# A change to a kernel

A Trainium2 kernel in Tile for eight cores. Each change is traced through the code before it is run; then its result is given, and at the end why.

## The inputs

From the reference program:

~~~python
kernel_name = 'mk_vit_tower_d1_tok_img1024_r4_b313bd'
~~~

The reference program's inputs, by name, type and shape, before any split over the cores:

~~~text
x: bfloat16 [16, 256, 256, 1]
L0_tok_Wa: bfloat16 [1024, 1]
L0_tok_ba: bfloat16 [1]
L0_tok_Wd1: bfloat16 [3072, 3]
L0_tok_bd1: bfloat16 [3]
L0_tok_Wd2: bfloat16 [12288, 3]
L0_tok_bd2: bfloat16 [3]
L0_tok_Wd3: bfloat16 [49152, 3]
L0_tok_bd3: bfloat16 [3]
L0_attn_Wq: bfloat16 [16, 16, 256]
L0_attn_bq: bfloat16 [16, 16]
L0_attn_Wk: bfloat16 [16, 16, 256]
L0_attn_bk: bfloat16 [16, 16]
L0_attn_Wv: bfloat16 [16, 16, 256]
L0_attn_bv: bfloat16 [16, 16]
L0_ffn_router_w1: bfloat16 [256, 128]
L0_ffn_router_w2: bfloat16 [128, 16]
L0_ffn_w1: bfloat16 [16, 256, 512]
L0_ffn_w2: bfloat16 [16, 256, 512]
L0_ffn_w3: bfloat16 [16, 512, 256]
~~~

## The kernel

This version passes the check below. Lines that stand in the diff are not repeated here, as marked.

~~~python
import numpy as np
import ml_dtypes
import concourse.tile as tile
import concourse.bass as bass
from concourse import mybir
from concourse.kernels.custom_comms.mesh import tile_mesh_allgather_device
F32 = mybir.dt.float32
BF = mybir.dt.bfloat16
F16 = mybir.dt.float16
AF = mybir.ActivationFunctionType
ALU = mybir.AluOpType
AX = mybir.AxisListType.X
PSUM = bass.MemoryType.PSUM
def input_shard_spec():
    return {"x": (("core_a", "core_b", "hbm"), None, None, None)}
def _haar(n, lev):
    s = 1 << lev
    m = n // s
    lo = np.zeros((m, n))
    hi = np.zeros((m, n))
    for i in range(m):
        lo[i, i * s:(i + 1) * s] = 1.0 / s
        hi[i, i * s:i * s + s // 2] = 1.0 / s
        hi[i, i * s + s // 2:(i + 1) * s] = -1.0 / s
    return np.concatenate([lo, hi], 0)
def _consts():
    f = [_haar(128, l) for l in (1, 2, 3)]
    FT = np.concatenate([a.T for a in f], 1)
    I1 = f[0] * 2
    I2 = np.zeros((128, 256))
    I3 = np.zeros((128, 256))
    for b in range(2):
# ... lines 33 to 58 stand in the diff
    V, S, G, T = nc.vector, nc.scalar, nc.gpsimd, nc.tensor
    NI = 2
    c16n, cbn, c32n = _consts()
    d16 = nc.inline_tensor(c16n, name="c16")
    dbf = nc.inline_tensor(cbn, name="cbf")
# ... lines 64 to 122 stand in the diff
        nc.sync.dma_start(out=rw2[:], in_=ins["L0_ffn_router_w2"][:, :])
        w1 = [sb.tile([128, 2, 2, 512], BF, name=f"w1_{p}") for p in range(8)]
        w2 = [sb.tile([128, 2, 2, 512], BF, name=f"w2_{p}") for p in range(8)]
        w3 = [sb.tile([128, 2, 4, 256], BF, name=f"w3_{p}") for p in range(8)]
        for p in range(8):
            for e in range(2):
                nc.sync.dma_start(out=w1[p][:, e], in_=ins["L0_ffn_w1"][2 * p + e].rearrange("(k q) f -> q k f", q=128))
                nc.sync.dma_start(out=w2[p][:, e], in_=ins["L0_ffn_w2"][2 * p + e].rearrange("(k q) f -> q k f", q=128))
                nc.sync.dma_start(out=w3[p][:, e], in_=ins["L0_ffn_w3"][2 * p + e].rearrange("(k q) f -> q k f", q=128))
        FT = c16[:, 0:224]
        I1 = c16[:, 224:352]
# ... lines 134 to 157 stand in the diff
                src = pt[:, 0:512]
                if n == 2:
# ... lines 160 to 168 stand in the diff
            G.memset(X3[i][:], 0.0)
            G.memset(X3g[i][:], 0.0)
        w4 = [sb.tile([128, 3, 4], F32, name=f"w4_{i}") for i in range(NI)]
        for i in range(NI):
            V.memset(w4[i][:], 0.0)
        va = [sb.tile([128, 2, 16, 17], F16, name=f"va{i}") for i in range(NI)]
        mx = [sb.tile([128, 2, 4, 4, 32], F16, name=f"mx{i}") for i in range(NI)]
        for i in range(NI):
            G.memset(va[i][:, :, :, 16:17], 1.0)
            G.memset(mx[i][:], 0.0)
        def ln(i, tag, src_sb, src):
            st = wk.tile([128, 2, 6], F32, name="st", tag=f"st{i}")
            mv = wk.tile([128, 2, 2], F32, name="mv", tag=f"mv{i}")
            rs = wk.tile([128, 2], F32, name="rs", tag=f"rs{i}")
            nm = wk.tile([128, 2], F32, name="nm", tag=f"nm{i}")
            for s in range(2):
                V.bn_stats(out=st[:, s], in_=src[:, s])
                V.bn_aggr(out=mv[:, s], in_=st[:, s])
            ve = wk.tile([128, 2], F32, name="ve", tag=f"ve{i}")
            V.tensor_scalar(out=ve[:], in0=mv[:, :, 1], scalar1=1e-5, scalar2=None, op0=ALU.add)
            G.tensor_tensor(out=rs[:], in0=ve[:], in1=nhalf[:, 0:2], op=ALU.pow)
            V.scalar_tensor_tensor(out=nm[:], in0=mv[:, :, 0], scalar=-1.0, in1=rs[:], op0=ALU.mult, op1=ALU.mult)
            xn = wk.tile([128, 2, 256], F16, name="xn", tag=f"xn{i}", bufs=1)
# ... lines 192 to 254 stand in the diff
            V.reciprocal(out=s3[:], in_=s3[:])
            V.tensor_tensor(out=w4[i][:, :, 1:4], in0=E3, in1=s3[:].unsqueeze(2).broadcast_to([128, 3, 3]), op=ALU.mult)
            V.tensor_scalar(out=w4[i][:, 2, 0:1], in0=w4[i][:, 2, 0:1], scalar1=0.5, scalar2=0.5, op0=ALU.mult, op1=ALU.add)
            tm = tk.tile([128, 3, 4], F32, name="tm", tag="tm")
            V.tensor_tensor(out=tm[:], in0=w4[i][:], in1=cm, op=ALU.mult)
            g = tk.tile([128, 3, 2], F32, name="g", tag="g")
            V.tensor_tensor(out=g[:], in0=tm[:, :, 1:3], in1=tm[:, :, 0:4:3], op=ALU.add)
            X1g = tk.tile([128, 2, 2, 128], F16, name="X1g", tag="X1g")
            X2g = tk.tile([128, 2, 64], F16, name="X2g", tag="X2g")
            for h in range(2):
                V.tensor_scalar(out=X1g[:].rearrange("p b c (h j) -> p (b c) h j", h=2)[:, :, h], in0=X1[:].rearrange("p b c (h j) -> p (b c) h j", h=2)[:, :, h],
                                scalar1=g[:, 0, h:h + 1], scalar2=None, op0=ALU.mult)
                V.tensor_scalar(out=X2g[:].rearrange("p c (h j) -> p c h j", h=2)[:, :, h], in0=X2[:].rearrange("p c (h j) -> p c h j", h=2)[:, :, h],
# ... lines 268 to 285 stand in the diff
                for c in range(2):
                    T.matmul(o[:, c * 128:c * 128 + 128], lhsT=U1[:, c, b], rhs=I1, start=False, stop=False, skip_group_check=True)
                T.matmul(o, lhsT=U2[:, 256 + b * 128:384 + b * 128], rhs=I3, start=False, stop=True, skip_group_check=True)
            hs = sb.tile([128, 2, 256], F32, name=f"hs{i}")
# ... lines 290 to 398 stand in the diff
                V.max(out=m8[:, r], in_=src[:])
                V.match_replace(out=wo[:], in_to_replace=m8[:, r], in_values=src[:], imm_value=-3e38)
            sel = wo
            V.tensor_tensor(out=sel[:], in0=wo[:], in1=lg[:], op=ALU.not_equal)
            ng = wk.tile([16, 1], F32, name="ng", tag=f"ng{i}", bufs=1)
            V.tensor_scalar(out=ng[:], in0=m8[:, 0, 0:1], scalar1=-1.0, scalar2=None, op0=ALU.mult)
            E = wk.tile([16, 256], F32, name="Er", tag=f"th{i}", bufs=1)
            Z = wk.tile([16, 2], F32, name="Z", tag=f"Z{i}", bufs=1)
            S.activation(out=E[:], in_=lg[:], func=AF.Exp, bias=ng[:], scale=1.0, accum_out=Z[:, 0:1])
            Em = E
            V.scalar_tensor_tensor(out=Em[:], in0=E[:], scalar=0.5, in1=sel[:], op0=ALU.mult, op1=ALU.mult, accum_out=Z[:, 1:2])
            dn = wk.tile([16, 2], F32, name="dn", tag=f"dn{i}", bufs=1)
            V.tensor_scalar(out=dn[:, 0:1], in0=Z[:, 0:1], scalar1=0.5e-9, scalar2=None, op0=ALU.mult)
            V.scalar_tensor_tensor(out=dn[:, 1:2], in0=Z[:, 1:2], scalar=1.0, in1=dn[:, 0:1], op0=ALU.mult, op1=ALU.add)
            V.reciprocal(out=dn[:, 0:1], in_=dn[:, 1:2])
            wt = wk.tile([16, 256], F16, name="wt", tag=f"wt{i}", bufs=1)
            V.tensor_scalar(out=wt[:], in0=Em[:], scalar1=dn[:, 0:1], scalar2=0.5, op0=ALU.mult, op1=ALU.mult)
            cu = wk.tile([16, 256], F32, name="cu", tag=f"th{i}", bufs=1)
# ... lines 417 to 493 stand in the diff
~~~

## The check

Each version is built for the chip and then run in the instruction-level simulator with its race detector on. The run must end, and the outputs must be finite and agree with the reference within bounds. A version can fail by a data race, a semaphore race, a deadlock, NaN or inf, wrong values, a read of memory that it has not written, or a refusal by the build. The simulator fills memory that was never written with NaN and refuses most reads of bytes that still belong to an earlier tile. Tile gives a tile its slot at its first write; tiles of one tag take their slots in the order in which the code first writes them, while other ready work may be reordered; a deadlock over slots is found when the kernel is built.

## Change 1, to the kernel above

~~~diff
--- before.py
+++ after.py
@@ -33,26 +33,22 @@
         I2[b * 64:(b + 1) * 64, b * 128:(b + 1) * 128] = f[1] * 4
         I3[b * 32:(b + 1) * 32, b * 128:(b + 1) * 128] = f[2] * 8
     ident = np.eye(128)
-    epair = np.zeros((128, 8, 2, 64))
-    for p in range(8):
-        for e2 in range(2):
-            epair[2 * p + e2, p, e2, :] = 1.0
-    c16 = np.concatenate([FT, I1, I2, I3, ident, epair.reshape(128, 1024)], 1).astype(np.float16)
+    iota = np.tile(np.arange(1, 65), (128, 1))
+    c16 = np.concatenate([FT, I1, I2, I3, ident, iota], 1).astype(np.float16)
     q = np.arange(128)
     mask = np.where(q[None, :] > q[:, None], -1e30, 0.0)
     cb = np.concatenate([ident, np.tile(mask, (1, 4)), np.tile(mask.T, (1, 4))], 1).astype(ml_dtypes.bfloat16)
     dm = np.zeros((128, 320))
     for j in range(32):
-        dm[j, j * 3:(j + 1) * 3] = 2.0
-        dm[j, 96 + j * 3:96 + (j + 1) * 3] = 4.0
-        dm[j, 192 + j * 4:192 + (j + 1) * 4] = 8.0
+        for l in range(3):
+            dm[j, l * 96 + j * 3:l * 96 + j * 3 + 3] = 2.0 ** (l + 1)
+        dm[j, 288 + j] = 8.0
     cm = np.zeros((128, 3, 4))
     p = np.arange(128)
     for l, hi in enumerate([p >= 64, (p % 64) >= 32, (p % 32) >= 16]):
         cm[:, l, 1] = cm[:, l, 3] = hi
         cm[:, l, 0] = cm[:, l, 2] = ~hi
-    cidx = (p % 64 + 1)[:, None]
-    c32 = np.concatenate([dm, cm.reshape(128, 12), cidx, np.full((128, 4), -0.5), np.ones((128, 128))], 1).astype(np.float32)
+    c32 = np.concatenate([dm, cm.reshape(128, 12), np.full((128, 4), -0.5), np.ones((128, 128))], 1).astype(np.float32)
     return c16, cb, c32
 def kernel(tc, ins, outs):
     nc = tc.nc
@@ -64,59 +60,64 @@
     d32 = nc.inline_tensor(c32n, name="c32")
     with tc.sbuf_pool(name="sb", bufs=1) as sb, \
             tc.sbuf_pool(name="wk", bufs=2) as wk, \
-            tc.tile_pool(name="ps", bufs=6, space=PSUM) as ps, \
-            tc.tile_pool(name="pa", bufs=1, space=PSUM) as pa:
+            tc.tile_pool(name="ps", bufs=2, space=PSUM) as ps:
         tkc = tc.sbuf_pool(name="tk", bufs=2)
         tk = tkc.__enter__()
-        def bank(dt=F32):
-            return ps.tile([128, 512 if dt == F32 else 1024], dt, name="b", tag="b")
+        def bank(tag, dt=F32):
+            n = 512 if dt == F32 else 1024
+            return ps.tile([128, n * (2 if tag == "b" else 1)], dt, name=tag, tag=tag)[:, 0:n]
+        def bank2():
+            return ps.tile([128, 1024], F32, name="b", tag="b")
         xt = [tk.tile([128, 2, 256], BF, name=f"x{i}", bufs=1) for i in range(NI)]
-        for i in range(NI):
-            nc.sync.dma_start(out=xt[i][:], in_=ins["x"][i].rearrange("(b p) c o -> p b (c o)", p=128))
         c16 = sb.tile([128, c16n.shape[1]], F16, name="c16")
         cbf = sb.tile([128, cbn.shape[1]], BF, name="cbf")
         c32 = sb.tile([128, c32n.shape[1]], F32, name="c32")
-        nc.scalar.dma_start(out=c16[:], in_=d16[:])
         W1 = tk.tile([128, 2, 2, 2, 192], BF, name="W1", bufs=1)
         W2 = tk.tile([128, 2, 2, 96], BF, name="W2", bufs=1)
-        W3 = tk.tile([128, 2, 2, 16, 4], BF, name="W3", bufs=1)
-        G.memset(W1[0:64, :, :, 0, :], 0.0)
-        G.memset(W2[:], 0.0)
-        G.memset(W3[:], 0.0)
-        d3 = ins["L0_tok_Wd3"].rearrange("(n b p c j) k -> n p b c (j k)", n=3, b=2, p=64, c=2, j=64)
+        W3 = tk.tile([128, 2, 128], BF, name="W3", bufs=1)
+        wq = [tk.tile([128, 2, 256], BF, name=f"wn{n}", bufs=1) for n in "qkv"]
+        rows = sb.tile([1, 1024], BF, name="rows")
+        brow = tk.tile([1, 16], BF, name="brow", bufs=1)
+        onr = sb.tile([1, 256], BF, name="onr")
+        bv = sb.tile([128, 256], BF, name="bv")
+        V.memset(W1[0:64, 0], 0.0)
+        V.memset(W2[:], 0.0)
+        V.memset(W3[:], 0.0)
+        V.memset(rows[:], 0.0)
+        V.memset(onr[:], 1.0)
+        rw = rows[:].rearrange("p (n h k) -> p n h k", n=2, k=32)
+        V.memset(rw[:, 1, :, 16:17], 1.0)
+        xs = lambda i: nc.sync.dma_start(out=xt[i][:], in_=ins["x"][i].rearrange("(b p) c o -> p b (c o)", p=128))
+        xs(0)
+        nc.scalar.dma_start(out=c16[:], in_=d16[:])
+        d3 = ins["L0_tok_Wd3"].rearrange("(n b p f j) k -> n p b (f j k)", n=3, b=2, p=64, f=2)
         d2 = ins["L0_tok_Wd2"].rearrange("(n b p c j) k -> n b p c (j k)", n=3, b=2, p=32, c=2, j=32)
-        d1 = ins["L0_tok_Wd1"].rearrange("(n b p c j) k -> n b p c j k", n=3, b=2, p=16, c=2, j=16)
-        da = ins["L0_tok_Wa"].rearrange("(b p c j) k -> b p c j k", b=2, p=16, c=2, j=16)
-        for b in range(2):
-            nc.sync.dma_start(out=W1[0:64, b, :, 1, :], in_=d3[1][:, b])
-            nc.sync.dma_start(out=W1[64:128, b, :, 0, :], in_=d3[0][:, b])
-            nc.scalar.dma_start(out=W1[64:128, b, :, 1, :], in_=d3[2][:, b])
+        d1 = ins["L0_tok_Wd1"].rearrange("(n b p c j) k -> n b p c (j k)", n=3, b=2, p=16, c=2, j=16)
+        da = ins["L0_tok_Wa"].rearrange("(b p c j) k -> b p c (j k)", b=2, p=16, c=2, j=16)
+        w1d = lambda r, h: W1[r * 64:r * 64 + 64, h].rearrange("p b c f -> p b (c f)")
+        nc.sync.dma_start(out=w1d(0, 1), in_=d3[1])
+        nc.sync.dma_start(out=w1d(1, 0), in_=d3[0])
+        nc.scalar.dma_start(out=w1d(1, 1), in_=d3[2])
         nc.scalar.dma_start(out=c32[:], in_=d32[:])
-        nc.scalar.dma_start(out=cbf[:], in_=dbf[:])
         for b in range(2):
             o = b * 64
-            G.dma_start(out=W2[o:o + 32, :, 1, :], in_=d2[1][b])
-            G.dma_start(out=W2[o + 32:o + 64, :, 0, :], in_=d2[0][b])
-            G.dma_start(out=W2[o + 32:o + 64, :, 1, :], in_=d2[2][b])
+            G.dma_start(out=W2[o:o + 32, 1], in_=d2[1][b])
+            nc.sync.dma_start(out=W2[o + 32:o + 64, 0], in_=d2[0][b])
+            nc.sync.dma_start(out=W2[o + 32:o + 64, 1], in_=d2[2][b])
             o = b * 32
-            for c in range(2):
-                nc.sync.dma_start(out=W3[o:o + 16, c, 1, :, 0:3], in_=d1[1][b][:, c])
-                nc.sync.dma_start(out=W3[o + 16:o + 32, c, 0, :, 0:3], in_=d1[0][b][:, c])
-                nc.scalar.dma_start(out=W3[o + 16:o + 32, c, 1, :, 0:3], in_=d1[2][b][:, c])
-                nc.scalar.dma_start(out=W3[o:o + 16, c, 0, :, 3:4], in_=da[b][:, c])
-        bdt = sb.tile([128, 10], BF, name="bdt")
+            G.dma_start(out=W3[o:o + 16, :, 48:96], in_=d1[1][b])
+            G.dma_start(out=W3[o + 16:o + 32, :, 0:48], in_=d1[0][b])
+            nc.sync.dma_start(out=W3[o + 16:o + 32, :, 48:96], in_=d1[2][b])
+            nc.sync.dma_start(out=W3[o:o + 16, :, 96:112], in_=da[b])
         for n, (k, w) in enumerate([("L0_tok_bd3", 3), ("L0_tok_bd2", 3), ("L0_tok_bd1", 3), ("L0_tok_ba", 1)]):
-            G.dma_start(out=bdt[:, 3 * n:3 * n + w], in_=ins[k].rearrange("(o k) -> o k", o=1).broadcast_to([128, w]))
-        wq = [tk.tile([128, 2, 256], BF, name=f"wn{n}", bufs=1) for n in "qkv"]
+            G.dma_start(out=brow[:, 3 * n:3 * n + w], in_=ins[k].rearrange("(o k) -> o k", o=1))
         for t, n in zip(wq, "qkv"):
             nc.sync.dma_start(out=t[:], in_=ins[f"L0_attn_W{n}"].rearrange("h d e -> (h d) e").rearrange("(b p) e -> p b e", p=128))
-        bp = tk.tile([128, 4, 32], BF, name="bp", bufs=1)
-        V.memset(bp[:], 0.0)
-        V.memset(bp[32:36, :, 16:17], 1.0)
-        nc.scalar.dma_start(out=bp[0:4, :, 0:16], in_=ins["L0_attn_bq"].rearrange("(g h) d -> g h d", h=4))
-        nc.scalar.dma_start(out=bp[32:36, :, 0:16], in_=ins["L0_attn_bk"].rearrange("(g h) d -> g h d", h=4))
-        bv = sb.tile([128, 256], BF, name="bv")
-        nc.scalar.dma_start(out=bv[:], in_=ins["L0_attn_bv"].rearrange("h d -> (h d)").rearrange("(o k) -> o k", o=1).broadcast_to([128, 256]))
+        xs(1)
+        nc.sync.dma_start(out=cbf[:], in_=dbf[:])
+        for n, k in enumerate(("L0_attn_bq", "L0_attn_bk")):
+            nc.sync.dma_start(out=rw[:, n, :, 0:16], in_=ins[k].rearrange("(o h) d -> o h d", o=1))
+        nc.sync.dma_start(out=bv[:], in_=ins["L0_attn_bv"].rearrange("h d -> (h d)").rearrange("(o k) -> o k", o=1).broadcast_to([128, 256]))
         rw1 = sb.tile([128, 2, 128], BF, name="rw1")
         rw2 = sb.tile([128, 16], BF, name="rw2")
         nc.sync.dma_start(out=rw1[:], in_=ins["L0_ffn_router_w1"].rearrange("(k p) f -> p k f", p=128))
@@ -134,24 +135,20 @@
         I2 = c16[:, 352:608]
         I3 = c16[:, 608:864]
         idh = c16[:, 864:992]
-        ep = c16[:, 992:2016]
+        iota = c16[:, 992:1056]
         idb = cbf[:, 0:128]
         mA = cbf[:, 128:640]
         mT = cbf[:, 640:1152]
         dm = c32[0:32, 0:320]
         cm = c32[:, 320:332].rearrange("p (l k) -> p l k", l=3)
-        cidx = c32[:, 332:333]
-        nhalf = c32[:, 333:337]
-        ones = c32[0:32, 337:465]
+        nhalf = c32[:, 332:336]
+        ones = c32[0:32, 336:464]
         WqT = sb.tile([128, 2, 16, 32], BF, name="WqT")
         WkT = sb.tile([128, 2, 16, 32], BF, name="WkT")
         WvT = sb.tile([128, 2, 256], BF, name="WvT")
-        bqk = sb.tile([128, 36], F32, name="bqk")
         def prep_weights():
-            G.memset(WqT[:], 0.0)
-            G.memset(WkT[:], 0.0)
             for n in range(3):
-                pt = bank(BF)
+                pt = bank("g", BF)
                 for eb in range(2):
                     for hb in range(2):
                         T.transpose(pt[:, eb * 256 + hb * 128:eb * 256 + hb * 128 + 128], wq[n][:, hb, eb * 128:eb * 128 + 128], idb)
@@ -160,9 +157,8 @@
                     S.copy(out=WvT[:], in_=src.rearrange("p (b f) -> p b f", b=2))
                 else:
                     S.copy(out=(WqT, WkT)[n][:, :, :, 0:16], in_=src.rearrange("p (b h d) -> p b h d", b=2, d=16))
-            pt = bank(BF)
-            T.transpose(pt[:, 0:36], bp[0:36].rearrange("p h d -> p (h d)"), idb[0:36, 0:36])
-            V.tensor_copy(bqk[:], pt[:, 0:36])
+        G.memset(WqT[:], 0.0)
+        G.memset(WkT[:], 0.0)
         X3 = [tk.tile([128, 2, 2, 32], F16, name=f"X3_{i}", bufs=1) for i in range(NI)]
         X3g = [tk.tile([128, 2, 2, 32], F16, name=f"X3g{i}", bufs=1) for i in range(NI)]
         for i in range(NI):
@@ -192,63 +188,64 @@
             for s in range(2):
                 S.activation(out=xn[:, s], in_=src_sb[:, s], func=AF.Identity, scale=rs[:, s:s + 1], bias=nm[:, s:s + 1])
             xT = wk.tile([128, 2, 256], F16, name="xT", tag=f"xT{i}", bufs=1)
-            pt = bank(F16)
+            pt = bank(tag, F16)
             for d in range(2):
                 for s in range(2):
                     T.transpose(pt[:, d * 256 + s * 128:d * 256 + s * 128 + 128], xn[:, s, d * 128:d * 128 + 128], idh)
             S.copy(out=xT[:].rearrange("p b s -> p (b s)"), in_=pt[:, 0:512])
             return xn, xT
-        def tok(i):
+        def tok(i, tg):
             TT = tk.tile([128, 2, 448], F16, name="TT", tag="TT")
             for cb in range(2):
-                pt = bank()
+                pt = bank(tg)
                 for b in range(2):
                     for lo, n, o in ((0, 128, 0), (128, 64, 256), (192, 32, 384)):
                         T.matmul(pt[:, o + b * n:o + b * n + n], lhsT=xt[i][:, b, cb * 128:cb * 128 + 128], rhs=FT[:, lo:lo + n], start=True, stop=True)
-                (S.copy if cb else V.tensor_copy)(out=TT[:, cb], in_=pt[:, 0:448])
+                S.copy(out=TT[:, cb], in_=pt[:, 0:448])
             X1 = tk.tile([128, 2, 2, 128], F16, name="X1", tag="X1")
             X2 = tk.tile([128, 2, 64], F16, name="X2", tag="X2")
-            pa_ = bank()
+            pa_ = bank(tg)
             for b in range(2):
                 for c in range(2):
                     T.matmul(pa_[:, b * 256 + c * 128:b * 256 + c * 128 + 128], lhsT=TT[:, c, b * 128:b * 128 + 128], rhs=FT[:, 0:128], start=True, stop=True)
             S.copy(out=X1[:].rearrange("p b c j -> p (b c j)"), in_=pa_[:])
-            pb = bank()
+            pb = bank(tg)
             for c in range(2):
                 T.matmul(pb[:, c * 64:c * 64 + 64], lhsT=TT[:, c, 256:384], rhs=FT[:, 128:192], start=True, stop=True)
                 T.matmul(pb[0:64, 128 + c * 32:160 + c * 32], lhsT=TT[:, c, 384:448], rhs=FT[:, 192:224], start=True, stop=True)
             V.tensor_copy(out=X2[:].rearrange("p c j -> p (c j)"), in_=pb[:, 0:128])
             V.tensor_copy(out=X3[i][0:64, 0].rearrange("p c j -> p (c j)"), in_=pb[0:64, 128:192])
             x3 = X3[i][:, 0]
-            lg = bank()
+            lg = bank(tg)
             n = 0
             for b in range(2):
                 for c in range(2):
                     for h in range(2):
                         for j in range(2):
-                            T.matmul(lg[0:32, 0:96], lhsT=X1[:, b, c, h * 64 + j * 32:h * 64 + j * 32 + 32], rhs=W1[:, b, c, h, j * 96:j * 96 + 96], start=n == 0, stop=n == 15)
+                            T.matmul(lg[0:32, 0:96], lhsT=X1[:, b, c, h * 64 + j * 32:h * 64 + j * 32 + 32], rhs=W1[:, h, b, c, j * 96:j * 96 + 96], start=n == 0, stop=n == 15)
                             n += 1
             for c in range(2):
                 for h in range(2):
-                    T.matmul(lg[0:32, 96:192], lhsT=X2[:, c, h * 32:h * 32 + 32], rhs=W2[:, c, h], start=c + h == 0, stop=c + h == 2)
+                    T.matmul(lg[0:32, 96:192], lhsT=X2[:, c, h * 32:h * 32 + 32], rhs=W2[:, h, c], start=c + h == 0, stop=c + h == 2)
             for c in range(2):
-                T.matmul(lg[0:32, 192:320], lhsT=x3[:, c], rhs=W3[:, c].rearrange("p h j k -> p (h j k)"), start=c == 0, stop=c == 1)
+                T.matmul(lg[0:32, 192:320], lhsT=x3[:, c], rhs=W3[:, c], start=c == 0, stop=c == 1)
             t1 = tk.tile([32, 320], F32, name="t1", tag="t1")
             V.tensor_tensor(out=t1[:], in0=lg[0:32, 0:320], in1=dm, op=ALU.mult)
             pr = tk.tile([32, 10], F32, name="pr", tag="pr")
-            V.tensor_reduce(out=pr[:, 0:6], in_=t1[:, 0:192].rearrange("p (l j k) -> p l k j", l=2, k=3), axis=AX, op=ALU.add)
-            V.tensor_reduce(out=pr[:, 6:10], in_=t1[:, 192:320].rearrange("p (j k) -> p k j", k=4), axis=AX, op=ALU.add)
-            lp = bank()
-            T.matmul(lp[:, 0:10], lhsT=ones, rhs=pr[:], start=True, stop=True)
+            V.tensor_reduce(out=pr[:, 0:9].rearrange("p (l k) -> p l k", l=3), in_=t1[:, 0:288].rearrange("p (l j k) -> p l k j", l=3, k=3), axis=AX, op=ALU.add)
+            V.tensor_reduce(out=pr[:, 9:10], in_=t1[:, 288:320], axis=AX, op=ALU.add)
+            lp = bank(tg)
+            T.matmul(lp[:, 0:10], lhsT=ones, rhs=pr[:], start=True, stop=False)
+            T.matmul(lp[:, 0:10], lhsT=onr[:, 0:128], rhs=brow[:, 0:10], start=False, stop=True)
             L = tk.tile([128, 10], F32, name="L", tag="L")
-            V.tensor_tensor(out=L[:], in0=lp[:, 0:10], in1=bdt[:], op=ALU.add)
             L3 = L[:, 0:9].rearrange("p (l k) -> p l k", l=3)
+            lp3 = lp[:, 0:9].rearrange("p (l k) -> p l k", l=3)
             m3 = tk.tile([128, 3], F32, name="m3", tag="m3")
-            V.tensor_reduce(out=m3[:], in_=L3, axis=AX, op=ALU.max)
-            V.tensor_tensor(out=L3, in0=L3, in1=m3[:].unsqueeze(2).broadcast_to([128, 3, 3]), op=ALU.subtract)
+            V.tensor_reduce(out=m3[:], in_=lp3, axis=AX, op=ALU.max)
+            V.tensor_tensor(out=L3, in0=lp3, in1=m3[:].unsqueeze(2).broadcast_to([128, 3, 3]), op=ALU.subtract)
             E = tk.tile([128, 9], F32, name="E", tag="E")
             S.activation(out=E[:], in_=L[:, 0:9], func=AF.Exp)
-            S.activation(out=w4[i][:, 2, 0:1], in_=L[:, 9:10], func=AF.Tanh, scale=0.5)
+            S.activation(out=w4[i][:, 2, 0:1], in_=lp[:, 9:10], func=AF.Tanh, scale=0.5)
             E3 = E[:].rearrange("p (l k) -> p l k", l=3)
             s3 = tk.tile([128, 3], F32, name="s3", tag="s3")
             V.tensor_reduce(out=s3[:], in_=E3, axis=AX, op=ALU.add)
@@ -268,18 +265,18 @@
                                 scalar1=g[:, 1, h:h + 1], scalar2=None, op0=ALU.mult)
                 V.tensor_scalar(out=X3g[i][0:64, 0].rearrange("p c (h j) -> p c h j", h=2)[:, :, h], in0=X3[i][0:64, 0].rearrange("p c (h j) -> p c h j", h=2)[:, :, h],
                                 scalar1=g[0:64, 2, h:h + 1], scalar2=None, op0=ALU.mult)
-            ua = bank()
+            ua = bank(tg)
             for c in range(2):
                 for b in range(2):
                     T.matmul(ua[:, c * 256 + b * 128:c * 256 + b * 128 + 128], lhsT=X1g[:, b, c], rhs=I1, start=True, stop=True)
             U1 = tk.tile([128, 2, 2, 128], F16, name="U1", tag="U1")
             S.copy(out=U1[:].rearrange("p c b r -> p (c b r)"), in_=ua[:])
-            ub = bank()
+            ub = bank(tg)
             T.matmul(ub[:, 0:256], lhsT=X2g[:].rearrange("p c j -> p (c j)"), rhs=I2, start=True, stop=True)
             T.matmul(ub[:, 256:512], lhsT=X3g[i][:].rearrange("p a c j -> p (a c j)"), rhs=I3, start=True, stop=True)
             U2 = tk.tile([128, 512], F16, name="U2", tag="U2")
             V.tensor_copy(out=U2[:], in_=ub[:])
-            y = bank()
+            y = bank(tg)
             for b in range(2):
                 o = y[:, b * 256:b * 256 + 256]
                 T.matmul(o, lhsT=U2[:, b * 128:b * 128 + 128], rhs=I2, start=b == 0, stop=False, skip_group_check=True)
@@ -290,109 +287,105 @@
             S.copy(out=hs[:].rearrange("p s d -> p (s d)"), in_=y[:])
             return hs
         def qkv(i, hs):
-            _, xT = ln(i, "a", hs, hs)
+            _, xT = ln(i, "g", hs, hs)
             hb = hs
             for s in range(2):
                 G.tensor_tensor(out=hb[:, s], in0=hs[:, s], in1=bv[:], op=ALU.add)
             qT = sb.tile([128, 4, 256], F16, name=f"qT{i}")
             kT = sb.tile([128, 4, 256], F16, name=f"kT{i}")
-            for (w, o, bo) in ((WqT, qT, 0), (WkT, kT, 32)):
-                for gp in range(2):
-                    pt = bank()
-                    for g2 in range(2):
-                        g = gp * 2 + g2
-                        for eb in range(2):
-                            T.matmul(pt[:, g2 * 256:g2 * 256 + 256], lhsT=w[:, eb, g * 4:g * 4 + 4].rearrange("p h d -> p (h d)"), rhs=xT[:, eb], start=eb == 0, stop=eb == 1)
-                    for g2 in range(2):
-                        g = gp * 2 + g2
-                        if bo:
-                            S.activation(out=o[:, g], in_=pt[:, g2 * 256:g2 * 256 + 256], func=AF.Identity, bias=bqk[:, bo + g:bo + g + 1], scale=1.0)
-                        else:
-                            V.tensor_scalar(out=o[:, g], in0=pt[:, g2 * 256:g2 * 256 + 256], scalar1=bqk[:, bo + g:bo + g + 1], scalar2=None, op0=ALU.add)
-            pt = bank()
+            for n, (w, o) in enumerate(((WqT, qT), (WkT, kT))):
+                pt = bank2()
+                for g in range(4):
+                    po = pt[:, g * 256:g * 256 + 256]
+                    T.matmul(po, lhsT=rows[:, n * 512 + g * 128:n * 512 + g * 128 + 128], rhs=onr[:], start=True, stop=False)
+                    for eb in range(2):
+                        T.matmul(po, lhsT=w[:, eb, g * 4:g * 4 + 4].rearrange("p h d -> p (h d)"), rhs=xT[:, eb], start=False, stop=eb == 1)
+                S.copy(out=o[:].rearrange("p g q -> p (g q)"), in_=pt[:])
+            pt = bank("g")
             for s in range(2):
                 for eb in range(2):
                     T.matmul(pt[:, s * 256:s * 256 + 256], lhsT=xT[:, eb, s * 128:s * 128 + 128], rhs=WvT[:, eb], start=eb == 0, stop=eb == 1)
             S.copy(out=va[i][:, :, :, 0:16], in_=pt[:].rearrange("p (s h d) -> p s h d", s=2, d=16))
             return qT, kT, hb
         def attn(i, qT, kT, hb):
-            def chunk1(qb, gp):
-                bs = [bank() for _ in range(4)]
-                for b in bs:
-                    if qb == 0:
-                        T.matmul(b[:], lhsT=idb, rhs=mA, start=True, stop=False, skip_group_check=True)
+            for qb, t in ((0, 0), (0, 1), (1, 0), (1, 1), (1, 2), (1, 3)):
+                pt = bank2()
+                w = 256 if qb else 128
+                pv = pt[:].rearrange("p (b n k) -> p b n k", b=2, k=w)
+                for b in range(2):
+                    if qb:
+                        T.matmul(pv[:, b, :, 128:256], lhsT=idb, rhs=mA[:, 0:256].rearrange("p (n k) -> p n k", n=2), start=True, stop=False, skip_group_check=True)
                     else:
-                        T.matmul(b[:].rearrange("p (g k) -> p g k", g=2)[:, :, 128:256], lhsT=idb, rhs=mA[:, 0:256].rearrange("p (g k) -> p g k", g=2), start=True, stop=False, skip_group_check=True)
-                for n in range(4 if qb == 0 else 2):
-                    g = n if qb == 0 else gp * 2 + n
-                    w = 128 if qb == 0 else 256
-                    for hh in range(4):
-                        T.matmul(bs[hh][:, n * w:n * w + w], lhsT=qT[32 * hh:32 * hh + 32, g, qb * 128:qb * 128 + 128], rhs=kT[32 * hh:32 * hh + 32, g, 0:w],
+                        T.matmul(pt[:, b * 512:b * 512 + 512], lhsT=idb, rhs=mA, start=True, stop=False, skip_group_check=True)
+                for n in range(2 if qb else 4):
+                    g = t if qb else t * 2 + n // 2
+                    a = n % 2
+                    for b in range(2):
+                        hh = 2 * a + b
+                        T.matmul(pv[:, b, n], lhsT=qT[32 * hh:32 * hh + 32, g, qb * 128:qb * 128 + 128], rhs=kT[32 * hh:32 * hh + 32, g, 0:w],
                                  start=False, stop=True, skip_group_check=True, tile_position=(32 * hh, 0))
-                for hh in range(4):
-                    ng = 4 if qb == 0 else 2
-                    g0 = 0 if qb == 0 else gp * 2
-                    V.tensor_reduce(out=mx[i][:, qb, g0:g0 + ng, hh, 16:17], in_=bs[hh][:].rearrange("p (g k) -> p g k", g=ng), axis=AX, op=ALU.max, negate=True)
-            chunk1(0, 0)
-            chunk1(1, 0)
-            chunk1(1, 1)
-            pt = bank(F16)
+                if qb:
+                    V.tensor_reduce(out=mx[i][:, 1, t, :, 16].rearrange("p (a b) -> p b a", b=2), in_=pv, axis=AX, op=ALU.max, negate=True)
+                else:
+                    V.tensor_reduce(out=mx[i][:, 0, 2 * t:2 * t + 2, :, 16].rearrange("p g (a b) -> p b (g a)", b=2), in_=pv, axis=AX, op=ALU.max, negate=True)
+            pt = bank("b", F16)
             for g in range(4):
                 for qb in range(2):
                     T.transpose(pt[:, g * 256 + qb * 128:g * 256 + qb * 128 + 128], mx[i][:, qb, g].rearrange("p h d -> p (h d)"), idh)
             qa = qT
-            V.tensor_tensor(out=qa[:].rearrange("p g q -> p (g q)"), in0=pt[:], in1=qT[:].rearrange("p g q -> p (g q)"), op=ALU.add)
+            V.tensor_tensor(out=qa[:].rearrange("p g q -> p (g q)"), in0=pt[:, 0:1024], in1=qT[:].rearrange("p g q -> p (g q)"), op=ALU.add)
             P0 = [sb.tile([128, 8, 256], F16, name=f"P0{k}_{i}", tag=f"big{k}_{i}") for k in range(2)]
             P1 = sb.tile([128, 16, 128], F16, name=f"P1_{i}", tag=f"big2_{i}")
-            def chunk2(kb, gp):
-                bs = [bank() for _ in range(4)]
-                for b in bs:
-                    if kb == 1:
-                        T.matmul(b[:], lhsT=idb, rhs=mT, start=True, stop=False, skip_group_check=True)
+            for kb, t in ((0, 0), (0, 1), (0, 2), (0, 3), (1, 0), (1, 1)):
+                pt = bank2()
+                w = 128 if kb else 256
+                pv = pt[:].rearrange("p (b n k) -> p b n k", b=2, k=w)
+                for b in range(2):
+                    if kb:
+                        T.matmul(pt[:, b * 512:b * 512 + 512], lhsT=idb, rhs=mT, start=True, stop=False, skip_group_check=True)
                     else:
-                        T.matmul(b[:].rearrange("p (g k) -> p g k", g=2)[:, :, 0:128], lhsT=idb, rhs=mT[:, 0:256].rearrange("p (g k) -> p g k", g=2), start=True, stop=False, skip_group_check=True)
+                        T.matmul(pv[:, b, :, 0:128], lhsT=idb, rhs=mT[:, 0:256].rearrange("p (n k) -> p n k", n=2), start=True, stop=False, skip_group_check=True)
                 for n in range(4 if kb else 2):
-                    g = n if kb else gp * 2 + n
-                    w = 128 if kb else 256
-                    for hh in range(4):
-                        T.matmul(bs[hh][:, n * w:n * w + w], lhsT=kT[32 * hh:32 * hh + 32, g, kb * 128:kb * 128 + 128], rhs=qa[32 * hh:32 * hh + 32, g, kb * 128:256],
+                    g = t * 2 + n // 2 if kb else t
+                    a = n % 2
+                    for b in range(2):
+                        hh = 2 * a + b
+                        T.matmul(pv[:, b, n], lhsT=kT[32 * hh:32 * hh + 32, g, kb * 128:kb * 128 + 128], rhs=qa[32 * hh:32 * hh + 32, g, kb * 128:256],
                                  start=False, stop=True, skip_group_check=True, tile_position=(32 * hh, 0))
-                for hh in range(4):
-                    ng = 4 if kb else 2
-                    dst = P1[:, hh::4] if kb else P0[gp][:, hh:8:4]
-                    S.activation(out=dst, in_=bs[hh][:].rearrange("p (g k) -> p g k", g=ng), func=AF.Exp, scale=0.25)
-            chunk2(0, 0)
-            chunk2(0, 1)
-            chunk2(1, 0)
+                if kb:
+                    dst = P1[:, t * 8:t * 8 + 8].rearrange("p (n b) q -> p b n q", b=2)
+                else:
+                    dst = P0[t // 2][:, (t % 2) * 4:(t % 2) * 4 + 4].rearrange("p (n b) q -> p b n q", b=2)
+                S.activation(out=dst, in_=pv, func=AF.Exp, scale=0.25)
             h2 = hb
+            o = bank2()
             for qb in range(2):
-                o = bank()
                 for h in range(16):
-                    ov = o[:, h * 17:h * 17 + 17]
+                    ov = o[:, qb * 512 + h * 17:qb * 512 + h * 17 + 17]
                     T.matmul(ov, lhsT=P0[h // 8][:, h % 8, qb * 128:qb * 128 + 128], rhs=va[i][:, 0, h], start=True, stop=qb == 0)
                     if qb:
                         T.matmul(ov, lhsT=P1[:, h], rhs=va[i][:, 1, h], start=False, stop=True)
-                ov = o[:, 0:272].rearrange("p (h d) -> p h d", d=17)
-                rc = wk.tile([128, 16, 1], F32, name="rc", tag=f"rc{i}")
-                V.reciprocal(out=rc[:], in_=ov[:, :, 16:17])
-                tm = wk.tile([128, 16, 16], F32, name="tmo", tag=f"tmo{i}", bufs=1)
-                V.tensor_tensor(out=tm[:], in0=ov[:, :, 0:16], in1=rc[:].broadcast_to([128, 16, 16]), op=ALU.mult)
-                V.tensor_tensor(out=h2[:, qb], in0=tm[:].rearrange("p h d -> p (h d)"), in1=hb[:, qb], op=ALU.add)
+            ov = o[:].rearrange("p (b f) -> p b f", b=2)[:, :, 0:272].rearrange("p b (h d) -> p b h d", d=17)
+            rc = wk.tile([128, 2, 16, 1], F32, name="rc", tag=f"rc{i}")
+            V.reciprocal(out=rc[:], in_=ov[:, :, :, 16:17])
+            tm = wk.tile([128, 2, 16, 16], F32, name="tmo", tag=f"tmo{i}", bufs=1)
+            V.tensor_tensor(out=tm[:], in0=ov[:, :, :, 0:16], in1=rc[:].broadcast_to([128, 2, 16, 16]), op=ALU.mult)
+            V.tensor_tensor(out=h2[:].rearrange("p s d -> p (s d)"), in0=tm[:].rearrange("p b h d -> p (b h d)"), in1=hb[:].rearrange("p s d -> p (s d)"), op=ALU.add)
             return h2
-        def route(i, h2):
-            xn, xT = ln(i, "f", h2, h2)
-            pt = bank()
+        def route(i, h2, tg):
+            xn, xT = ln(i, tg, h2, h2)
+            pt = bank(tg)
             for eb in range(2):
                 T.matmul(pt[:, 0:256], lhsT=rw1[:, eb], rhs=xT[:, eb], start=eb == 0, stop=eb == 1)
             th = wk.tile([128, 256], F32, name="th", tag=f"th{i}", bufs=1)
             S.activation(out=th[:], in_=pt[:, 0:256], func=AF.Tanh, scale=0.5)
             hid = wk.tile([128, 256], F16, name="hid", tag=f"hid{i}", bufs=1)
             V.scalar_tensor_tensor(out=hid[:], in0=th[:], scalar=1.0, in1=pt[:, 0:256], op0=ALU.add, op1=ALU.mult)
-            pl = bank()
+            pl = bank(tg)
             T.matmul(pl[0:16, 0:256], lhsT=rw2[:], rhs=hid[:], start=True, stop=True)
             lg = wk.tile([16, 256], F32, name="lg", tag=f"lg{i}", bufs=1)
             wo = wk.tile([16, 256], F32, name="wo", tag=f"wo{i}", bufs=1)
-            V.tensor_scalar(out=lg[:], in0=pl[0:16, 0:256], scalar1=0.5, scalar2=None, op0=ALU.mult)
+            S.activation(out=lg[:], in_=pl[0:16, 0:256], func=AF.Copy, scale=0.5)
             m8 = wk.tile([16, 8, 8], F32, name="m8", tag=f"m8{i}", bufs=1)
             for r in range(8):
                 src = lg if r == 0 else wo
@@ -417,77 +410,98 @@
             V.tensor_tensor_scan(out=cu[:], data0=sel[:], data1=sel[:], initial=0.0, op0=ALU.add, op1=ALU.max)
             key = wk.tile([16, 256], F16, name="key", tag=f"key{i}", bufs=1)
             V.tensor_tensor(out=key[:], in0=cu[:], in1=sel[:], op=ALU.mult)
-            sT = sb.tile([128, 8, 256], F16, name=f"sT{i}", tag=f"big0_{i}")
-            for c in range(4):
-                pk = bank()
-                for p2 in range(2):
-                    p = c * 2 + p2
-                    T.matmul(pk[:, p2 * 256:p2 * 256 + 256], lhsT=ep[0:16, p * 128:p * 128 + 128], rhs=key[:], start=True, stop=True)
-                V.tensor_scalar(out=sT[:, 2 * c:2 * c + 2].rearrange("p a s -> p (a s)"), in0=pk[:], scalar1=cidx, scalar2=None, op0=ALU.is_equal)
+            pw = bank(tg, F16)
+            for n, t in enumerate((key, wt)):
+                for s in range(2):
+                    T.transpose(pw[:, n * 32 + s * 16:n * 32 + s * 16 + 16], t[:, s * 128:s * 128 + 128], idh[0:16, 0:16])
+            kw = wk.tile([128, 2, 2, 16], F16, name="kw", tag=f"kw{i}", bufs=1)
+            V.tensor_copy(out=kw[:].rearrange("p n s e -> p (n s e)"), in_=pw[:, 0:64])
             se = sb.tile([128, 2, 1024], F16, name=f"se{i}", tag=f"big1_{i}")
             for s in range(2):
-                pt = bank(F16)
-                for p in range(8):
-                    T.transpose(pt[:, p * 128:p * 128 + 128], sT[:, p, s * 128:s * 128 + 128], idh)
-                S.copy(out=se[:, s], in_=pt[:])
-            pw = bank(F16)
-            for s in range(2):
-                T.transpose(pw[:, s * 16:s * 16 + 16], wt[:, s * 128:s * 128 + 128], idh[0:16, 0:16])
-            wT = wk.tile([128, 2, 16], F16, name="wT", tag=f"wT{i}", bufs=1)
-            V.tensor_copy(out=wT[:].rearrange("p s e -> p (s e)"), in_=pw[:, 0:32])
-            pk = bank()
+                V.tensor_tensor(out=se[:, s].rearrange("p (e c) -> p e c", e=16), in0=iota.unsqueeze(1).broadcast_to([128, 16, 64]),
+                                in1=kw[:, 0, s].unsqueeze(2).broadcast_to([128, 16, 64]), op=ALU.is_equal)
+            xg = sb.tile([128, 2, 1024], F16, name=f"xg{i}", tag=f"big2_{i}")
+            for d in range(2):
+                for hf in range(2):
+                    pt = bank(tg)
+                    for s in range(2):
+                        T.matmul(pt[:, 0:512], lhsT=xn[:, s, d * 128:d * 128 + 128], rhs=se[:, s, hf * 512:hf * 512 + 512], start=s == 0, stop=s == 1)
+                    (S.copy if d else V.tensor_copy)(out=xg[:, d, hf * 512:hf * 512 + 512], in_=pt[:, 0:512])
+            pk = bank(tg)
             for p in range(8):
                 for s in range(2):
-                    T.matmul(pk[:, p * 16:p * 16 + 16], lhsT=se[:, s, p * 128:p * 128 + 128], rhs=wT[:, s], start=s == 0, stop=s == 1)
+                    T.matmul(pk[:, p * 16:p * 16 + 16], lhsT=se[:, s, p * 128:p * 128 + 128], rhs=kw[:, 1, s], start=s == 0, stop=s == 1)
             wtok = wk.tile([128, 8], F32, name="wtok", tag=f"wtok{i}", bufs=1)
             V.tensor_copy(out=wtok[0:64], in_=pk[0:64, 0:128:18])
             V.tensor_copy(out=wtok[64:128], in_=pk[64:128, 1:128:18])
-            xg = sb.tile([128, 2, 1024], F16, name=f"xg{i}", tag=f"big2_{i}")
-            for d in range(2):
-                for hf in range(2):
-                    pt = bank()
+            sT = sb.tile([128, 8, 256], F16, name=f"sT{i}", tag=f"big0_{i}")
+            for h in range(2):
+                pt = bank(tg, F16)
+                for p4 in range(4):
                     for s in range(2):
-                        T.matmul(pt[:], lhsT=xn[:, s, d * 128:d * 128 + 128], rhs=se[:, s, hf * 512:hf * 512 + 512], start=s == 0, stop=s == 1)
-                    (S.copy if d else V.tensor_copy)(out=xg[:, d, hf * 512:hf * 512 + 512], in_=pt[:])
+                        p = h * 4 + p4
+                        T.transpose(pt[:, p4 * 256 + s * 128:p4 * 256 + s * 128 + 128], se[:, s, p * 128:p * 128 + 128], idh)
+                S.copy(out=sT[:, h * 4:h * 4 + 4].rearrange("p a s -> p (a s)"), in_=pt[:, 0:1024])
             return sT, xg, wtok
         def ffn(i, h2, sT, xg, wtok, ob):
-            acc = pa.tile([128, 512], F32, name=f"acc{i}")
-            for p in range(8):
-                gb, vb = bank(), bank()
-                for (w, o) in ((w1, gb), (w2, vb)):
-                    for e in range(2):
+            acc = ps.tile([128, 512], F32, name=f"acc{i}", tag="acc", bufs=1)
+            hTs, yws = {}, {}
+            def hidden(p):
+                hT = hTs[p] = lt.tile([128, 2, 4, 64], BF, name="hT", tag="hT")
+                for e in range(2):
+                    gv = bank("g")
+                    for n, w in enumerate((w1, w2)):
                         for f in range(4):
                             for d in range(2):
-                                T.matmul(o[:, e * 256 + f * 64:e * 256 + f * 64 + 64], lhsT=w[p][:, e, d, f * 128:f * 128 + 128], rhs=xg[:, d, p * 128 + e * 64:p * 128 + e * 64 + 64], start=d == 0, stop=d == 1)
-                t = lt.tile([128, 512], F32, name="tf", tag="tf")
-                S.activation(out=t[:], in_=gb[:], func=AF.Tanh, scale=0.5)
-                u = lt.tile([128, 512], F32, name="uf", tag="uf")
-                V.scalar_tensor_tensor(out=u[:], in0=t[:], scalar=1.0, in1=gb[:], op0=ALU.add, op1=ALU.mult)
-                hT = lt.tile([128, 2, 4, 64], BF, name="hT", tag="hT")
-                V.tensor_tensor(out=hT[:].rearrange("p e f c -> p (e f c)"), in0=u[:], in1=vb[:], op=ALU.mult)
-                yp = bank()
+                                T.matmul(gv[:, n * 256 + f * 64:n * 256 + f * 64 + 64], lhsT=w[p][:, e, d, f * 128:f * 128 + 128],
+                                         rhs=xg[:, d, p * 128 + e * 64:p * 128 + e * 64 + 64], start=d == 0, stop=d == 1)
+                    t = lt.tile([128, 256], F32, name="tf", tag="tf")
+                    S.activation(out=t[:], in_=gv[:, 0:256], func=AF.Tanh, scale=0.5)
+                    u = lt.tile([128, 256], F32, name="uf", tag="uf")
+                    V.scalar_tensor_tensor(out=u[:], in0=t[:], scalar=1.0, in1=gv[:, 0:256], op0=ALU.add, op1=ALU.mult)
+                    ho = hT[:, e].rearrange("p f c -> p (f c)")
+                    if e:
+                        vs = lt.tile([128, 256], F32, name="vs", tag="vs")
+                        S.copy(out=vs[:], in_=gv[:, 256:512])
+                        G.tensor_tensor(out=ho, in0=u[:], in1=vs[:], op=ALU.mult)
+                    else:
+                        V.tensor_tensor(out=ho, in0=u[:], in1=gv[:, 256:512], op=ALU.mult)
+            def down(p):
+                yp = ps.tile([128, 256], F32, name="yp", tag="y", bufs=1)
                 for f in range(4):
                     for e in range(2):
-                        T.matmul(yp[64 * e:64 * e + 64, 0:256], lhsT=hT[:, e, f], rhs=w3[p][:, e, f], start=f == 0, stop=f == 3, tile_position=(0, 64 * e), skip_group_check=True)
-                yw = lt.tile([128, 256], BF, name="yw", tag="yw")
-                S.activation(out=yw[:], in_=yp[:, 0:256], func=AF.Copy, scale=wtok[:, p:p + 1])
+                        T.matmul(yp[64 * e:64 * e + 64], lhsT=hTs[p][:, e, f], rhs=w3[p][:, e, f], start=f == 0, stop=f == 3, tile_position=(0, 64 * e), skip_group_check=True)
+                yws[p] = lt.tile([128, 256], BF, name="yw", tag="yw")
+                S.activation(out=yws[p][:], in_=yp[:], func=AF.Copy, scale=wtok[:, p:p + 1])
+            def scatter(p):
                 for s in range(2):
-                    T.matmul(acc[:, s * 256:s * 256 + 256], lhsT=sT[:, p, s * 128:s * 128 + 128], rhs=yw[:], start=p == 0 and s == 0, stop=p == 7, skip_group_check=True)
-            V.tensor_tensor(out=ob[:, i].rearrange("p s d -> p (s d)"), in0=acc[:], in1=h2[:].rearrange("p s d -> p (s d)"), op=ALU.add)
-        ob = sb.tile([128, NI, 2, 256], BF, name="ob")
-        hs = [tok(0)]
+                    T.matmul(acc[:, s * 256:s * 256 + 256], lhsT=sT[:, p, s * 128:s * 128 + 128], rhs=yws[p][:], start=p == 0 and s == 0, stop=p == 7, skip_group_check=True)
+            for p in range(10):
+                if p < 8:
+                    hidden(p)
+                if 0 < p < 9:
+                    down(p - 1)
+                if p > 1:
+                    scatter(p - 2)
+            V.tensor_tensor(out=ob[:].rearrange("p s d -> p (s d)"), in0=acc[:], in1=h2[:].rearrange("p s d -> p (s d)"), op=ALU.add)
+        def gather(i, ob):
+            every = lt.tile([128, 8, 512], BF, name="every", tag=f"every{i}", bufs=1)
+            tile_mesh_allgather_device(tc, every[:], ob[:].rearrange("p s d -> p (s d)"), "R p f -> S p R f", replica_groups=[list(range(8))])
+            for r in range(8):
+                nc.sync.dma_start(out=outs[0][2 * r + i].rearrange("(s p) d -> p s d", p=128), in_=every[:, r].rearrange("p (s d) -> p s d", s=2))
+        ob = [sb.tile([128, 2, 256], BF, name=f"ob{i}") for i in range(NI)]
+        hs = [tok(0, "g")]
         prep_weights()
-        hs.append(tok(1))
+        a0 = qkv(0, hs[0])
+        hs.append(tok(1, "b"))
         tkc.__exit__(None, None, None)
         with tc.sbuf_pool(name="lt", bufs=2) as lt:
-            a = [qkv(i, hs[i]) for i in range(NI)]
-            h2 = [None] * NI
-            for i in range(NI):
-                h2[i] = attn(i, *a[i])
-                r = route(i, h2[i])
-                ffn(i, h2[i], *r, ob)
-            every = lt.tile([128, 8, NI * 512], BF, name="every", bufs=1)
-            tile_mesh_allgather_device(tc, every[:], ob[:].rearrange("p i s d -> p (i s d)"), "R p f -> S p R f", replica_groups=[list(range(8))])
-            for r in range(8):
-                (nc.sync if r % 2 else nc.scalar).dma_start(out=outs[0][2 * r:2 * r + 2].rearrange("i (s p) d -> p i s d", p=128),
-                                                            in_=every[:, r].rearrange("p (i s d) -> p i s d", i=2, s=2))
+            h20 = attn(0, *a0)
+            a1 = qkv(1, hs[1])
+            r0 = route(0, h20, "g")
+            h21 = attn(1, *a1)
+            ffn(0, h20, *r0, ob[0])
+            r1 = route(1, h21, "b")
+            gather(0, ob[0])
+            ffn(1, h21, *r1, ob[1])
+            gather(1, ob[1])
~~~

### Trace

1. The hunks, in diff order.
- `_consts`: `epair` and `cidx` go, `iota` arrives (c16 is 1056 wide); `dm` is re-laid as 3×96+32; c32 is 464 wide.
- Pools: `ps` has bufs=2 with tags "g", "b", "acc", "y". `bank` returns a slice and `bank2` a two-bank tile.
- Loads: W1, W2 and W3 get new axis orders; `rows`, `brow` and `onr` replace `bp`, `bqk` and `bdt`.
- `tok`: new indices for W1 to W3, bias through a second matmul into `lp`.
- `qkv`: bias by K=1 matmuls into a two-bank tile.
- `attn`: two banks in place of four, heads split as `hh = 2 * a + b`.
- `route`: `se` is built from `iota` and `kw`; `sT` is transposed from `se`.
- `ffn`: a three-stage pipeline with tags hT, tf, uf, vs, yw.
- Tail: two gathers and a new call order.

2. PSUM space. "b" is 1024 fp32 = 4096 bytes, two banks, times 2 = 4. "g" is 1 × 2 = 2. "acc" is 1 and "y" is 1. The sum is 8 banks exactly. The F16 form of "b" is 2048 × 2 bytes, again two banks, so the slot size is unchanged.

3. Constants. 224+128+256+256+128 = 992, so `iota = c16[:, 992:1056]` fits. c32: 320+12 = 332, `nhalf` 332:336, `ones` 336:464. `dm` for l=0,1,2 gives 2, 4, 8 at l*96+3j and 8 at 288+j. The reductions read 0:288 as (l j k) and 288:320, which agrees.

4. W1: `w1d(0, 1)` takes `d3[1]`, `w1d(1, 0)` takes `d3[0]`, `w1d(1, 1)` takes `d3[2]`, each [64, 2, 384]. The fourth block is `V.memset(W1[0:64, 0], 0.0)`. The read `W1[:, h, b, c, ...]` uses the same order. W2[.., h, c] agrees with `d2[1][b]` at h=1. W3 columns: h=0 at 0:48, h=1 at 48:96, `da` at 96:112; 112:128 keeps the memset zeros. All bytes read have a writer.

5. `brow` has no memset. Its DMAs write 0:3, 3:6, 6:9, 9:10, and the only read is `brow[:, 0:10]`. `L` column 9 is unwritten, but Exp reads `L[:, 0:9]` and Tanh reads `lp[:, 9:10]`. The `lp` group opens with `start=True` and the second matmul adds. VectorE's subtraction has one PSUM input, as the Trainium skill's PSUM page requires.

6. `qkv` bias: g=3, n=1 reads rows 896:1024, heads 12 to 15 with 32 columns each. Column 16 is 1 for k and 0 for q, as the old `bp` gave. Each 256-column group closes before the next `start=True` in its bank, so clearing the bits harms no open sum. The K=1 matmul and the K=128 matmuls after it share row group 0.

7. `route`: could `key` be misplaced? `kw[:, 0, s]` holds key per token and expert, and `se` at e*64+c is 1 where key = c+1. Expert 2p+e2 lies at p*128+e2*64, so `xg`, `pk` (18p and 18p+1) and `sT` agree. Tags big0, big1 and big2 are each first written by the P tile and then by the route tile, with equal 4 KiB sizes.

8. `ffn` pipeline. p=0: hidden(0). p=1: hidden(1), down(0). p=2: hidden(2) takes hT's slot of p=0, which down(0) has read; then down(1), scatter(0). p=9: scatter(7) alone. yw 2 reuses the slot of yw 0, read by scatter(0) one trip earlier. GpSimd's product reads `u` and `vs`, both SBUF. `acc` opens once, at p=0 and s=0; s=1 finds its bits clear and overwrites. No slot cycle appears.

9. Gathers: `every0` and `every1` are separate 8 KiB tiles, and output index 2r+i matches. The inside of `tile_mesh_allgather_device` is not printed. lt falls from about 27 KiB to 25 KiB, while `tmo` and `rows` add some 4 KiB against c16's loss of almost 2 KiB; growth is small.

10. `attn` layout. For qb=1 the reduce writes "p b a" over heads 2a+b, and `pv` gives [b, n=a]. For qb=0, n = 2g'+a, and the output view (g a) has steps 128 and 64, which merge. P1's head is 8t+2n+b and P0's 4t+2n+b; both are right.

11. Do the row tiles still keep to separate banks? Before, `bs[hh]` gave each row tile its own bank. Now `T.matmul(pv[:, b, n], ... tile_position=(32 * hh, 0))` with `hh = 2 * a + b` runs, for qb=0, t=0: n=0 sends hh=0 to bank 0 and hh=1 to bank 1; n=1 sends hh=2 to bank 0 and hh=3 to bank 1; n=2 returns to hh=0 and hh=1. So row tiles 0 and 64 both write bank 0, all four quadrants, one matmul apart, and row tiles 32 and 96 write bank 1.

12. Does anything order hh=0 and hh=2? Both are TensorE instructions with disjoint row groups, and no matmul of full height stands between them. The Trainium skill's TensorE page says matmuls in distinct row groups run concurrently, starting about 4 ns apart. Its PSUM page says different row tiles may not access one bank at the same time, that software must synchronise them, and that such writes raise the collision error. The outputs are disjoint columns, which the page says does not help. Tile adds only queue order for two TensorE writes and leaves this case to the kernel. The mask matmul has K=128 and shares row groups with its followers, so it closes; hh=0 against hh=2 does not. The last trip (kb=1, t=1) has the same pattern.

13. Weighing. Indices, slots and writers close everywhere else. The open place is the two row tiles per bank in both score loops of `attn`, met first in attn(0), on every schedule, since the order of TensorE is fixed by the code. Finite values would still be right if the detector compares only byte ranges or treats TensorE's queue as ordered, which leaves a real chance of a pass. The forecast is a PSUM bank conflict.

Verdict before the run: it fails with a data race (chance of passing: 42 in 100).

### Result

The version failed with a data race.

~~~text
concourse.bass_interp.WorkerRaceCondition: Worker process crashed during simulation: 1 (exit code 1), 2 (exit code 1), 3 (exit code 1), 4 (exit code 1), 5 (exit code 1), 6 (exit code 1), 7 (exit code 1), 8 (exit code 1)
Worker 1 raised bass_rust.PsumBankConflict: PSUM bank conflict (core 0): PE WRITE(b_564) and the earlier PE WRITE(b_564) both use PSUM bank 4, partitions 0-31, and nothing orders them: the earlier instruction is PE instruction #324 and engine PE is only synchronized with PE instructions through #302. PSUM collision: two Tensor Engine matmuls from different row tiles (stationary operands at SBUF partitions 0 and 64, tiling mode 32x128) write the same PSUM bank quadrant (partitions 0-127 and 0-127) without ordering. The PE array runs different row tiles of one tiling mode concurrently; on trn2 t [cut]
Prior Instruction I-567 :  PE Matmult out=[dt.float32@b_564_set:[[1024, 128], [1, 128]]] in=[dt.float16@kT0_415_set:[[1024, 32], [1, 128]], dt.float16@qT0_414_set:[[1024, 32], [1, 128]]] start_tensor_calc=False stop_tensor_calc=True tile_size=(32, 128) tile_position=(0, 0) ldweights=False  layer=timed_kernel
Current Instruction I-569 :  PE Matmult out=[dt.float32@b_564_set+128:[[1024, 128], [1, 128]]] in=[dt.float16@kT0_415_set+65536:[[1024, 32], [1, 128]], dt.float16@qT0_414_set+65536:[[1024, 32], [1, 128]]] start_tensor_calc=False stop_tensor_calc=True tile_size=(32, 128) tile_position=(64, 0) ldweights=False  layer=timed_kernel
Prior Instruction Traceback:
File "kernel.py", line 499, in kernel
h20 = attn(0, *a0)
File "kernel.py", line 325, in attn
T.matmul(pv[:, b, n], lhsT=qT[32 * hh:32 * hh + 32, g, qb * 128:qb * 128 + 128], rhs=kT[32 * hh:32 * hh + 32, g, 0:w],
~~~

## Trying a fix

Steps 11 and 12 found it. I-567 is hh=0 with n=0, tile_position (0, 0); I-569 is hh=2 with n=1, at (64, 0) and column 128 of the same bank of b_564. Both score loops need one row tile per bank.

~~~diff
--- before.py
+++ after.py
@@ -319,14 +319,13 @@
                         T.matmul(pt[:, b * 512:b * 512 + 512], lhsT=idb, rhs=mA, start=True, stop=False, skip_group_check=True)
                 for n in range(2 if qb else 4):
-                    g = t if qb else t * 2 + n // 2
-                    a = n % 2
+                    g = t // 2 * 2 + n
+                    a = t % 2
                     for b in range(2):
                         hh = 2 * a + b
                         T.matmul(pv[:, b, n], lhsT=qT[32 * hh:32 * hh + 32, g, qb * 128:qb * 128 + 128], rhs=kT[32 * hh:32 * hh + 32, g, 0:w],
                                  start=False, stop=True, skip_group_check=True, tile_position=(32 * hh, 0))
-                if qb:
-                    V.tensor_reduce(out=mx[i][:, 1, t, :, 16].rearrange("p (a b) -> p b a", b=2), in_=pv, axis=AX, op=ALU.max, negate=True)
-                else:
-                    V.tensor_reduce(out=mx[i][:, 0, 2 * t:2 * t + 2, :, 16].rearrange("p g (a b) -> p b (g a)", b=2), in_=pv, axis=AX, op=ALU.max, negate=True)
+                g0 = t // 2 * 2
+                h0 = t % 2 * 2
+                V.tensor_reduce(out=mx[i][:, qb, g0:g0 + (2 if qb else 4), h0:h0 + 2, 16].rearrange("p g b -> p b g"), in_=pv, axis=AX, op=ALU.max, negate=True)
             pt = bank("b", F16)
             for g in range(4):
@@ -347,14 +346,11 @@
                         T.matmul(pv[:, b, :, 0:128], lhsT=idb, rhs=mT[:, 0:256].rearrange("p (n k) -> p n k", n=2), start=True, stop=False, skip_group_check=True)
                 for n in range(4 if kb else 2):
-                    g = t * 2 + n // 2 if kb else t
-                    a = n % 2
+                    g = t // 2 * 2 + n
+                    a = t % 2
                     for b in range(2):
                         hh = 2 * a + b
                         T.matmul(pv[:, b, n], lhsT=kT[32 * hh:32 * hh + 32, g, kb * 128:kb * 128 + 128], rhs=qa[32 * hh:32 * hh + 32, g, kb * 128:256],
                                  start=False, stop=True, skip_group_check=True, tile_position=(32 * hh, 0))
-                if kb:
-                    dst = P1[:, t * 8:t * 8 + 8].rearrange("p (n b) q -> p b n q", b=2)
-                else:
-                    dst = P0[t // 2][:, (t % 2) * 4:(t % 2) * 4 + 4].rearrange("p (n b) q -> p b n q", b=2)
+                dst = (P1 if kb else P0[t // 2])[:].rearrange("p (n a b) q -> p a b n q", a=2, b=2)[:, t % 2]
                 S.activation(out=dst, in_=pv, func=AF.Exp, scale=0.25)
             h2 = hb
~~~

With `a = t % 2` fixed for a trip, bank b receives only row tile 2a+b after its full-height mask; a reused slot waits for its reader. Trips still cover each (g, hh) once, and `mx`, `P0` and `P1` follow the new order. PSUM stays at 8 banks. The risks are a slip in the strided output views and a fault hidden later, in `route`, `ffn` or the two gathers, whose helper is not printed. Chance of passing: 77 in 100.

The patched version passed the check.

The run confirms that one row tile per bank clears the conflict in `attn`, and that the mended second score loop passes the check. No run tested that hunk alone, and the patched version was not run on a chip. The patch cures the fault. It keeps the two-bank tiles and gives up having all four row tiles in one tile: a tile now carries two, and the other two wait for the next.

## Why change 1 failed

The rule that decides the case stands on the Trainium skill's PSUM page: different row tiles may not write one bank quadrant at once, even in disjoint columns, and software must order them. Tile leaves TensorE's writes to queue order. Before the change `bs[hh]` gave each row tile its own bank. The fault is real on a chip: that page measured error 1004 for such writes at 4 or more columns, and these write 128 or 256.

The trace in hindsight. The forecast of the trace was right, and steps 11 and 12 decided it. One reason in step 13 goes too far: the code does not fix TensorE's order, since Tile may reorder ready work; the fault needs only two row tiles of one tiling mode writing one bank quadrant with nothing but queue order between them. The result settles the doubt left in step 13: the detector neither compares byte ranges only nor takes TensorE's queue as enough order between row tiles. The failing run stopped in the first score loop, so it did not show the same pattern in the second. Step 9 left the inside of `tile_mesh_allgather_device` open, as unprinted; the patched version ran both gathers and passed.

To carry over. When a change packs row-tiled matmuls into fewer PSUM banks, list for each bank which `tile_position` rows write it: two different row tiles of one tiling mode in one bank quadrant need an ordering beyond TensorE's queue, even for disjoint columns.
